# A change to a kernel

A Trainium2 kernel in raw Bass. Each change is traced through the code before it is run; then its result is given, and at the end why.

## The inputs

From the reference program:

~~~python
kernel_name = 'mk_adaln_d4_jaxref_r8_7465a9'
~~~

The reference program's inputs, by name, type and shape:

~~~text
L0_attn_hidden_states: float32 [1, 2048, 128]
L0_attn_w_dec_attn: float32 [128, 128]
L0_attn_w_out: float32 [128, 256]
L0_attn_b_out: float32 [128]
L0_ffn_w_r1: float32 [128, 32]
L0_ffn_b_r1: float32 [32]
L0_ffn_w_r2: float32 [32, 8]
L0_ffn_b_r2: float32 [8]
L0_ffn_w_h1: float32 [128, 32]
L0_ffn_b_h1: float32 [32]
L0_ffn_w_h2: float32 [32, 1]
L0_ffn_b_h2: float32 [1]
L0_ffn_expert_w1: float32 [8, 256, 64]
L0_ffn_expert_b1: float32 [8, 64]
L0_ffn_expert_w2: float32 [8, 64, 384]
L0_ffn_expert_b2: float32 [8, 384]
L0_ffn_w_s1: float32 [256, 64]
L0_ffn_b_s1: float32 [64]
L0_ffn_w_s2: float32 [64, 384]
L0_ffn_b_s2: float32 [384]
L0_ffn_shared_weight: float32 []
L0_ffn_w_f1: float32 [128, 256]
L0_ffn_b_f1: float32 [256]
L0_ffn_w_f2: float32 [256, 128]
L0_ffn_b_f2: float32 [128]
L0_ffn_integration_weight: float32 [128]
L0_ffn_mu: float32 [128]
L0_c: float32 [1, 128]
L0_wmod: float32 [128, 768]
L1_attn_w_qkv: float32 [384, 128]
L1_attn_w_out: float32 [128, 128]
L1_attn_b_out: float32 [128]
L1_attn_proj: float32 [8, 16, 128]
L1_ffn_w_in: float32 [512, 128]
L1_ffn_w_out: float32 [128, 256]
L1_ffn_w1: float32 [512, 128]
L1_ffn_w2: float32 [8, 128, 256]
L1_ffn_wg: float32 [2, 128]
L1_ffn_we: float32 [8, 128]
L1_ffn_gb: float32 [2]
L1_ffn_eb: float32 [8]
L1_c: float32 [1, 128]
L1_wmod: float32 [128, 768]
L2_attn_WQ: float32 [16, 8, 128]
L2_attn_WK: float32 [16, 8, 128]
L2_attn_WV: float32 [16, 8, 128]
L2_attn_WO: float32 [128, 128]
L2_attn_gamma: float32 [128]
L2_attn_beta: float32 [128]
L2_ffn_router_weight: float32 [128, 16]
L2_ffn_gate_up_proj: float32 [16, 128, 128]
L2_ffn_gate_up_proj_bias: float32 [16, 128]
L2_ffn_down_proj: float32 [16, 64, 128]
L2_ffn_down_proj_bias: float32 [16, 128]
L2_c: float32 [1, 128]
L2_wmod: float32 [128, 768]
L3_attn_Wz: float32 [128, 128]
L3_attn_bz: float32 [128]
L3_attn_Wx: float32 [128, 128]
L3_attn_bx: float32 [128]
L3_attn_WB: float32 [128, 16]
L3_attn_bB: float32 [16]
L3_attn_WC: float32 [128, 16]
L3_attn_bC: float32 [16]
L3_attn_Wdt: float32 [128, 128]
L3_attn_bdt: float32 [128]
L3_attn_A_log: float32 [128, 16]
L3_attn_Wout: float32 [128, 128]
L3_attn_bout: float32 [128]
L3_ffn_gate_w: float32 [128, 8]
L3_ffn_w1: float32 [8, 128, 512]
L3_ffn_w3: float32 [8, 128, 512]
L3_ffn_w2: float32 [8, 512, 128]
L3_c: float32 [1, 128]
L3_wmod: float32 [128, 768]
~~~

## The kernel

This version passes the check below. Parts that the changes do not touch are left out, as marked.

~~~python
import numpy as np
import concourse.bass as bass
from concourse import mybir
F32 = mybir.dt.float32
BF16 = mybir.dt.bfloat16
U32 = mybir.dt.uint32
ALU = mybir.AluOpType
ACT = mybir.ActivationFunctionType
AX = mybir.AxisListType
S, D, NT, NC, W = 2048, 128, 16, 4, 512
SPEC = [
    ("c0", [("ident", 128), ("mask", 128), ("mask0", 128), ("block", 128), ("iota", 16), ("ind", 16), ("ccol", 4)]),
    ("a0", [("wdec", 128), ("w1o", 128), ("w2o", 128), ("brow0", 128)]),
    ("f0", [("wr1", 32), ("br1", 1), ("wr2", 8), ("br2", 8), ("wh1", 32), ("bh1", 1), ("wh2", 1), ("bh2", 1),
            ("ew1", 1024), ("eb1", 4), ("ew2", 1536), ("eb2a", 384), ("eb2b", 384), ("ws1", 128), ("bs1", 1),
            ("ws2", 384), ("sw", 1), ("wf1", 256), ("bf1", 2), ("wf2", 256), ("bf2", 1), ("iw", 1), ("mu", 1)]),
    ("l1", [("wv1", 128), ("wo1", 128), ("bo1", 128), ("win", 512), ("wou", 256), ("w11", 512), ("w21", 2048),
            ("wge", 10), ("bge", 10)]),
    ("l2", [("wq", 128), ("wqs", 128), ("wk", 128), ("wks", 128), ("wvr", 1024), ("wo2", 128), ("gam", 1), ("bet", 1),
            ("rw", 16), ("gup", 2048), ("gb", 8), ("ub", 8), ("dwn", 1024), ("dbn", 128)]),
    ("l3", [("wz", 128), ("bz", 1), ("wx", 128), ("bx", 1), ("wbc", 32), ("bbc", 32), ("wdt", 128), ("bdt", 1),
            ("alog", 16), ("wo3", 128), ("bo3", 128), ("gw", 8)]),
]
TEMP = [("wmod", 4 * 768), ("wqkv", 24 * 128), ("proj", 8 * 128)]
GROUP_COLS = {g: sum(n for _, n in items) for g, items in SPEC}
NG = {"L0A": 0, "L0F": 1, "L1A": 2, "L1F": 3, "L2A": 4, "L2F": 5, "L3A": 6, "L3F": 7}
class Tok:
    def __init__(self, key, n, t):
        self.key, self.n, self.t = key, n, t
class Buf:
    def __init__(self, ap, w=()):
        self.ap, self.w = ap, list(w)
class Op:
    def __init__(self, alts, deps, queued=None):
        self.alts, self.deps, self.queued = alts, deps, queued
class Queues:
    ENG = ["PE", "ACT", "DVE", "POOL", "SP"]
    LAT = {"PE": 200, "ACT": 180, "DVE": 150, "POOL": 160, "SP": 0}
    def __init__(self):
        self.items = {e: [] for e in self.ENG}
        self.count = {}
        self.known = {e: {} for e in self.ENG}
        self.free = {e: 0.0 for e in self.ENG}
        self.tset = None
        self.warm = 0.0
    def start(self, alt, deps):
        eng, _, _, tset, _ = alt
# ... lines 48 to 51 left out
    def emit(self, alt, deps):
        eng, fn, cost, tset, dma = alt
# ... lines 54 to 56 left out
        if eng == "PE":
# ... lines 58 to 60 left out
            self.warm += cost + slow
            cost += slow
        need = {}
        for d in deps:
            if self.known[eng].get(d.key, 0) < d.n:
                need[d.key] = max(need.get(d.key, 0), d.n)
        self.known[eng].update(need)
        key, by = (dma, 16) if dma else (eng, 1)
        self.count[key] = self.count.get(key, 0) + by
        self.items[eng].append((sorted(need.items()), fn, key, by))
        self.free[eng] = t + (50 if dma else cost)
        return Tok(key, self.count[key], t + cost + (0 if dma else self.LAT[eng]))
class Slots:
    def __init__(self, bufs):
        self.bufs, self.promised, self.n, self.line = list(bufs), 0, len(bufs), []
    def take(self, k):
        self.bufs.sort(key=lambda b: max([x.t for x in b.w], default=0))
        out, self.bufs = self.bufs[:k], self.bufs[k:]
        return out
    def give(self, b, toks):
        b.w = list(toks)
        self.bufs.append(b)
class Strand:
    def __init__(self, pri, gen):
        self.pri, self.gen, self.value, self.done = pri, gen, None, False
        self.step(None)
    def step(self, val):
        try:
            self.req = self.gen.send(val)
        except StopIteration as e:
            self.done, self.value, self.req = True, e.value, None
def run(queues, streams):
    live = [Strand(pri, g) for pri, g in enumerate(streams)]
    while True:
        live = [s for s in live if not s.done]
        if not live:
            return
        best = None
        for s in live:
            req = s.req
            if isinstance(req, Op):
                alt = min(req.alts, key=lambda a: queues.start(a, req.deps) + a[2])
                k = (queues.start(alt, req.deps), s.pri)
                if best is None or k[0] < best[0][0] - 1 or (abs(k[0] - best[0][0]) <= 1 and k[1] < best[0][1]):
                    best = (k, s, alt)
                continue
            got = None
            if req[0] == "take" and len(req[1].bufs) >= req[2]:
                got = req[1].take(req[2])
            elif req[0] == "reserve":
                if s not in req[1].line:
                    req[1].line.append(s)
                if req[1].line[0] is s and req[1].n - req[1].promised >= req[2]:
                    req[1].line.pop(0)
                    req[1].promised += req[2]
                    got = True
            elif req[0] == "until" and req[1]():
                got = True
            elif req[0] == "spawn":
                got = [Strand(s.pri, g) for g in req[1]]
                live += got
            elif req[0] == "join" and all(x.done for x in req[1]):
                got = [x.value for x in req[1]]
            if got is not None:
                best = (None, s, got)
                break
        assert best is not None, ("stuck", [(s.pri, s.req[0], s.req[2:]) for s in live])
        k, s, what = best
        if k is not None and s.req.queued:
            s.req.queued()
        s.step(what if k is None else queues.emit(what, s.req.deps))
def par(gens, wide):
    todo, out = iter(enumerate(gens)), {}
    def worker():
        for i, g in todo:
            out[i] = yield from g
    hands = yield ("spawn", [worker() for _ in range(wide)])
    yield ("join", hands)
    return [out[i] for i in sorted(out)]
SETS = {"Gelu": ("gelu",), "Tanh": ("exp", "gelu"), "Exp": ("exp", "lnexp"), "Ln": ("lnexp",), "Sqrt": ("sqrt",)}
def width(ap):
    n = 1
    for k in ap.shape[1:]:
        n *= k
    return n
def build(nc, x_d, cs_d, w3_d, pk, temps, out_d):
    from contextlib import ExitStack
    ctx = ExitStack()
    with ctx:
        def sb(name, shape, dt=F32):
            return ctx.enter_context(nc.sbuf_tensor(name, shape, dt))
        Q = Queues()
        G = {g: sb("g_" + g, [128, n]) for g, n in GROUP_COLS.items()}
        V = {}
# ... lines 155 to 159 left out
        xs = sb("xs", [128, NT, D])
# ... lines 161 to 166 left out
        NTILE = 34
        tiles = sb("tiles", [128, NTILE * W])
        CQ = sb("CQ", [128, 16, 128])
        GR = sb("GR", [128, 8, 128])
        mc = sb("mc", [128, 24])
        pc = sb("pc", [128, 64])
        Acol = sb("Acol", [128, 16])
        brow2 = sb("brow2", [128, 128])
        identb = sb("identb", [128, 128], BF16)
        oneb = sb("oneb", [128, W], BF16)
        zerob = sb("zerob", [128, W], BF16)
        gwt = sb("gwt", [128, 128])
        carry2 = sb("carry2", [128, NC, 8])
        carry3 = sb("carry3", [128, NC, 16])
        sm = [sb(f"sm{c}", [128, 620]) for c in range(NC)]
        sm0 = [sb(f"sma{i}", [128, 12]) for i in range(NT)]
        smu = [sb(f"smu{c}", [128, 32], U32) for c in range(NC)]
        ohb_sb = sb("ohb", [128, W], BF16)
        psum = [ctx.enter_context(nc.psum_tensor(f"ps{i}", [128, W], F32)) for i in range(8)]
        PS = Slots([Buf(p[:, :]) for p in psum])
        TL = Slots([Buf(tiles[:, i * W:(i + 1) * W]) for i in range(NTILE)])
        SR = Slots([Buf(s) for s in S_buf])
        MK = Slots([Buf(mask_sb[:, :, :])])
        R3 = Slots([])
        VX = Slots([Buf(v[:, :, :, :]) for v in vext])
        def PEop(fn, cost, deps):
            return Op([("PE", fn, cost, None, None)], deps)
        def MM(chains, deps, passes=4, zero=True):
            cost = 0
            for out, prods in chains:
                cost += sum(passes * width(r) / 2.4 + 3 for _, r in prods)
            def fn(e):
                for out, prods in chains:
                    for i, (l, r) in enumerate(prods):
                        last = e.matmul(out, l, r, start=(i == 0), stop=(i == len(prods) - 1))
                return last
            return PEop(fn, cost, deps)
        def MMadd(prods, deps, stop=False, start=False):
            cost = sum(4 * width(r) / 2.4 + 3 for _, _, r in prods)
            def fn(e):
                for i, (o, l, r) in enumerate(prods):
                    last = e.matmul(o, l, r, start=start and i == 0, stop=stop and i == len(prods) - 1)
                return last
            return PEop(fn, cost, deps)
        def MMsum(prods, deps, left):
            at = []
            def queued():
                at.append(left[0])
                left[0] -= 1
            def fn(e):
                for i, (o, l, r) in enumerate(prods):
                    last = e.matmul(o, l, r, start=at[0] == left[1] and i == 0, stop=at[0] == 1 and i == len(prods) - 1)
                return last
            return Op([("PE", fn, sum(4 * width(r) / 2.4 + 3 for _, _, r in prods), None, None)], deps, queued)
        def TR(pairs, deps):
            def fn(e):
                for o, i in pairs:
                    last = e.transpose(o, i, V["ident"])
                return last
            return PEop(fn, len(pairs) * 107, deps)
        def AC(out, in_, func, deps, bias=0.0, scale=1.0, accum=None):
            f = getattr_act(func)
            def fn(e):
                if accum is not None:
                    return e.activation(out, in_, f, bias=bias, scale=scale, accum_out=accum)
                return e.activation(out, in_, f, bias=bias, scale=scale)
            cost = 70 + width(out) / 1.2 + 93 * (sum(not isinstance(x, float) for x in (bias, scale)) + (accum is not None))
            return Op([("ACT", fn, cost, SETS.get(func), None)], deps)
        def vec(fn, out, deps, eng, n=None, rate=1.0):
            n = n or width(out)
            c = {"DVE": 68 + rate * n / 0.96, "POOL": 120 + n * (3.5 if rate < 1 else 2.15)}
            return Op([(g, fn, c[g], None, None) for g in eng], deps)
        def TS(out, a, s1, s2, op0, op1, deps, eng=("DVE",), rate=1.0):
            if op1 is None:
                return vec(lambda e: e.tensor_scalar(out, a, s1, None, op0), out, deps, eng, rate=rate)
            return vec(lambda e: e.tensor_scalar(out, a, s1, s2, op0, op1), out, deps, eng, rate=rate)
        def TT(out, a, b, op, deps, eng=("DVE",)):
            return vec(lambda e: e.tensor_tensor(out, a, b, op), out, deps, eng)
        def STT(out, a, s, b, op0, op1, deps):
            return vec(lambda e: e.scalar_tensor_tensor(out=out, in0=a, scalar=s, in1=b, op0=op0, op1=op1),
                       out, deps, ("DVE",))
        def CP(out, a, deps, eng=("DVE",)):
            return vec(lambda e: e.tensor_copy(out, a), out, deps, eng)
        def EV(out, a, deps):
            return Op([("ACT", lambda e: e.activation(out, a, ACT.Copy), 60 + width(out) / 1.2, None, None),
                       ("DVE", lambda e: e.tensor_copy(out, a), 68 + width(out) / 0.96, None, None)], deps)
        def RED(out, a, op, deps, negate=False):
            return vec(lambda e: e.tensor_reduce(out, a, AX.X, op, negate=negate), a, deps, ("DVE",))
        def many(fns, n, deps, eng=("DVE",)):
            def fn(e):
                for f in fns:
                    last = f(e)
                return last
            return Op([(g, fn, len(fns) * (70 if g == "DVE" else 120) + n * (1.04 if g == "DVE" else 2.0), None, None)
                       for g in eng], deps)
        def DMA(out, in_, key, deps, size):
            return Op([("SP", lambda e: e.dma_start(out, in_), 2000 + size / 180.0, None, key)], deps)
        BOTH = ("DVE", "POOL")
        take = lambda pool, k=1: ("take", pool, k)
        load = {}
        done = {}
        xt = [None] * NC
        hTt, Vt = [None] * NC, [None] * NC
        L0A_last = []
        c2t, c3t = {}, {}
        def tile4(b):
            return b.rearrange("p (t n) -> p t n", t=4)
        def tl(ap, i):
            return ap[:, i * 128:(i + 1) * 128]
        tbase = {}
        at = 0
# ... lines 278 to 280 left out
        NTEMP = -(-at // W)
        wmod = tiles[:, 0:3072].rearrange("p (l n) -> p l n", l=4)
        wqkv = tiles[0:16, 3072:6144].rearrange("p (h n) -> p h n", h=24)
        proj = tiles[0:16, 6144:7168].rearrange("p (h n) -> p h n", h=8)
        def loads():
            tmp = TL.take(NTEMP)
            xv = x_d.rearrange("a (n p) d -> p (a n) d", p=128)
            load["c0"] = yield DMA(G["c0"][:, :], pk["c0"], "d_c0", [], 128 * 4 * GROUP_COLS["c0"])
            xt[0] = [(yield DMA(xs[:, 0:4, :], xv[:, 0:4, :], "d_x0", [], 1 << 18))]
            load["wmod"] = yield DMA(tiles[:, 0:3072], temps["wmod"], "d_wmod", [], 128 * 4 * 3072)
            load["a0"] = yield DMA(G["a0"][:, :], pk["a0"], "d_a0", [], 128 * 4 * GROUP_COLS["a0"])
            for c in range(1, NC):
                xt[c] = [(yield DMA(xs[:, 4 * c:4 * c + 4, :], xv[:, 4 * c:4 * c + 4, :], f"d_x{c}", [], 1 << 18))]
            load["f0"] = yield DMA(G["f0"][:, :], pk["f0"], "d_f0", [], 128 * 4 * GROUP_COLS["f0"])
            a = yield DMA(tiles[0:16, 3072:6144], temps["wqkv"], "d_wqkv", [], 16 * 4 * 3072)
            b = yield DMA(tiles[0:16, 6144:7168], temps["proj"], "d_proj", [], 16 * 4 * 1024)
            load["qkv"] = [a, b]
            for g in ("l1", "l2", "l3"):
                load[g] = yield DMA(G[g][:, :], pk[g], "d_" + g, [], 128 * 4 * GROUP_COLS[g])
            load["tmp"] = tmp
        def prep():
# ... lines 302 to 305 left out
            a = yield vec(lambda e: e.memset(oneb[:, :], 1.0), oneb[:, :], [], ("DVE",))
            done["oneb"] = a
            a = yield vec(lambda e: e.memset(zerob[:, :], 0.0), zerob[:, :], [], ("DVE",))
            done["zerob"] = a
            done["vones"] = []
            for v in vext:
                a = yield vec(lambda e, v=v: e.memset(v[:, :, :, 16:17], 1.0), v[:, :, :, 16], [], ("POOL",))
                done["vones"].append(a)
            a = yield vec(lambda e: e.memset(pc[:, 0:1], -0.5), pc[:, 0:1], [], ("POOL",))
            done["half"] = a
            a = yield AC(pc[:, 4:8], V["ccol"], "Tanh", [lc], scale=0.5)
            a = yield STT(pc[:, 8:12], pc[:, 4:8], 1.0, V["ccol"], ALU.add, ALU.mult, [a])
            a = yield TS(pc[:, 12:16], pc[:, 8:12], 0.5, None, ALU.mult, None, [a])
            sc = pc[:, 12:16]
            (b,) = yield take(PS)
            t = yield MM([(b.ap[:, 6 * l + s:6 * l + s + 1], [(wmod[:, l, 128 * s:128 * s + 128], sc[:, l:l + 1])])
                          for l in range(4) for s in range(6)], [a, lw] + b.w)
            t2 = yield CP(mc[:, :], b.ap[:, 0:24], [t])
            mc3 = mc[:, :].rearrange("p (l s) -> p l s", l=4)
            t3 = yield TS(mc3[:, :, 1:5:3], mc3[:, :, 1:5:3], 1.0, None, ALU.add, None, [t2])
            done["mc"] = t3
# ... lines 327 to 346 left out
            GA = lambda l: GR[:, l, :]
            GB = lambda l: GR[:, 4 + l, :]
# ... lines 349 to 396 left out
            l3 = load["l3"]
            t1 = yield AC(Acol[:, :], V["alog"], "Exp", [l3])
            t2 = yield TS(Acol[:, :], Acol[:, :], -1.0, None, ALU.mult, None, [t1])
            t3 = yield TS(V["wo3"], V["wo3"], 0.5, None, ALU.mult, None, [l3], BOTH)
            t3 = yield TT(V["wo3"], V["wo3"], GA(3), ALU.mult, [t3, ga], BOTH)
            t4 = yield TT(V["bo3"], V["bo3"], GA(3), ALU.mult, [l3, ga], BOTH)
            t5 = yield TS(V["bz"], V["bz"], 0.5, None, ALU.mult, None, [l3], BOTH)
            done["L3A"] = [t2, t3, t4, t5]
            t6 = yield TS(GB(3), GB(3), 0.5, None, ALU.mult, None, [gb], BOTH)
            done["L3F"] = [t6, l3]
        ring = {}
        def stream3():
            yield ("until", lambda: "l3" in load)
            for c in range(NC):
                for e in range(8):
                    (b,) = yield take(R3)
                    t = yield DMA(b.ap, w3_d[e], b.sem, b.w, 128 * 4 * 1536)
                    ring[c, e] = (b, t)
        def norm(c, k, deps):
            l, half = divmod(k, 2)
            st = sm[c][:, 0:24].rearrange("p (t n) -> p t n", t=4)
            mv = sm[c][:, 24:32].rearrange("p (t n) -> p t n", t=4)
            rs = sm[c][:, 32:36]
            a = yield many([lambda e, i=i: e.bn_stats(st[:, i, :], xs[:, 4 * c + i, :]) for i in range(4)], 512, xt[c])
            a = yield many([lambda e, i=i: e.bn_aggr(mv[:, i, :], st[:, i, :]) for i in range(4)], 104, [a])
            b = yield TS(rs, mv[:, :, 1], 1e-5, None, ALU.add, None, [a], ("POOL",))
            b = yield TT(rs, rs, pc[:, 0:1].broadcast_to([128, 4]), ALU.pow, [b, done["half"]], ("POOL",))
            (xn,) = yield take(TL)
            t = yield many([lambda e, i=i: e.tensor_scalar(tl(xn.ap, i), xs[:, 4 * c + i, :], mv[:, i, 0:1], rs[:, i:i + 1],
                                                           ALU.subtract, ALU.mult) for i in range(4)], 512, [b] + xn.w)
            (p,) = yield take(PS)
            t2 = yield TR([(tl(p.ap, i), tl(xn.ap, i)) for i in range(4)], [t, load["c0"]] + p.w)
            TL.give(xn, [t2])
            if deps is None:
                dst, w = hT0[:, c * W:(c + 1) * W], []
                h = Buf(dst)
            else:
                (h,) = yield take(TL)
                dst, w = h.ap, h.w
            o = 6 * l + 3 * half
            t3 = yield AC(dst, p.ap, "Identity", [t2, done["mc"]] + w, bias=mc[:, o:o + 1], scale=mc[:, o + 1:o + 2])
            PS.give(p, [t3])
            return h, t3, t
        def topk(c, E, lg, t):
            s = sm[c]
            mx = s[:, 100:132].rearrange("p (t n) -> p t n", t=4)
            ix = smu[c][:, :].rearrange("p (t n) -> p t n", t=4)
            ixf = s[:, 132:140].rearrange("p (t n) -> p t n", t=4)
            w = s[:, 140:148].rearrange("p (s t) -> p s t", s=2)
            oh = s[:, 160:160 + 8 * E].rearrange("p (t s n) -> p t s n", t=4, s=2)
            a = yield many([lambda e, i=i: e.max(mx[:, i, :], lg[:, i, :]) for i in range(4)], 4 * E, [t])
            b = yield many([lambda e, i=i: e.max_index(ix[:, i, :], mx[:, i, :], lg[:, i, :]) for i in range(4)], 8 * E, [a])
            b = yield CP(ixf, ix[:, :, 0:2], [b])
            io = V["iota"][:, 0:E].unsqueeze(1).broadcast_to([128, 4, E])
            o0 = yield TT(oh[:, :, 0, :], io, ixf[:, :, 0:1].broadcast_to([128, 4, E]), ALU.is_equal, [b])
            o1 = yield TT(oh[:, :, 1, :], io, ixf[:, :, 1:2].broadcast_to([128, 4, E]), ALU.is_equal, [b])
            a = yield TT(w[:, 1, :], mx[:, :, 1], mx[:, :, 0], ALU.subtract, [a])
            a = yield AC(w[:, 1, :], w[:, 1, :], "Exp", [a])
            d = yield TS(w[:, 0, :], w[:, 1, :], 1.0, None, ALU.add, None, [a])
            d = yield vec(lambda e: e.reciprocal(w[:, 0, :], w[:, 0, :]), w[:, 0, :], [d], ("DVE",))
            d = yield TT(w[:, 1, :], w[:, 1, :], w[:, 0, :], ALU.mult, [d])
            return oh, w, [o0, o1, d]
        def weights(c, E, oh, w, ts):
            s = sm[c]
            se = s[:, 300:300 + 4 * E].rearrange("p (t n) -> p t n", t=4)
            s2 = s[:, 364:364 + 4 * E].rearrange("p (t n) -> p t n", t=4)
            a = yield TT(se, oh[:, :, 0, :], w[:, 0, :].unsqueeze(2).broadcast_to([128, 4, E]), ALU.mult, ts)
            b = yield TT(s2, oh[:, :, 1, :], w[:, 1, :].unsqueeze(2).broadcast_to([128, 4, E]), ALU.mult, ts)
            a = yield TT(se, se, s2, ALU.add, [a, b])
            return se, a
        def project_out(c, a, t, w, ws):
            (p,) = yield take(PS)
            t2 = yield MM([(tl(p.ap, i), [(tl(a, i), w)]) for i in range(4)], t + ws + p.w)
            xc = xs[:, 4 * c:4 * c + 4, :]
            t3 = yield TT(xc, tile4(p.ap), xc, ALU.add, [t2] + xt[c])
            PS.give(p, [t3])
            xt[c] = [t3]
            return t2
# ... lines 475 to 482 left out
        def bias_rows(c, row, t):
            xc = xs[:, 4 * c:4 * c + 4, :]
            a = yield TT(xc, xc, row.unsqueeze(1).broadcast_to([128, 4, 128]), ALU.add, t + xt[c], ("POOL",))
            xt[c] = [a]
        def L0A(c):
# ... lines 488 to 507 left out
            def qtile(i):
# ... lines 509 to 545 left out
                for j0 in range(0, nk, 4):
# ... lines 547 to 552 left out
                    pr = [(tl(PT.ap, j - j0), Vp[:, j, :]) for j in js]
                    def fn(e, pr=pr, first=j0 == 0, fin=js[-1] == nk - 1, o=o):
                        for q, (a, b) in enumerate(pr):
                            x = e.matmul(o, a, b, start=first and q == 0, stop=fin and q == len(pr) - 1)
                        return x
# ... lines 558 to 569 left out
            a = yield TT(tile4(Bt.ap), tile4(Bt.ap), GR[:, 0, :].unsqueeze(1).broadcast_to([128, 4, 128]), ALU.mult,
                         [a, done["G0"]], BOTH)
            xc = xs[:, 4 * c:4 * c + 4, :]
            a = yield TT(xc, xc, tile4(Bt.ap), ALU.add, [a] + xt[c], BOTH)
            TL.give(Bt, [a])
            xt[c] = [a]
            TL.promised -= 8
            L0A_last.append(last + outs)
            if len(L0A_last) == NC:
                after = [t for ts in L0A_last for t in ts]
                for i in range(3):
                    R3.give(Buf(early[:, 3 * i * W:3 * (i + 1) * W]), after)
                    R3.bufs[-1].sem = f"r3_{i}"
                for i in range(9, 16):
                    TL.give(Buf(early[:, i * W:(i + 1) * W]), after)
                TL.n += 7
        def L0F(c):
            (mk,) = yield take(MK)
            yield ("reserve", TL, 23)
            yield ("until", lambda: "f0c" in done and "identb" in done and "gcol" in done)
            lf = load["f0"]
            fc = done["f0c"]
            I, tI, _ = yield from norm(c, 1, [])
            s = sm[c]
            (p,) = yield take(PS)
            t = yield MM([(p.ap[0:32, :], [(V["wr1"], I.ap)])], [tI, lf] + p.w)
# ... lines 596 to 614 left out
            tm = {}
            def mask(k, m):
                if True:
                    (p,) = yield take(PS)
# ... lines 619 to 816 left out
                t = yield TT(tile4(B.ap), tile4(p.ap), V["block"].unsqueeze(1).broadcast_to([128, 4, 128]), ALU.mult, [t] + B.w)
# ... lines 818 to 842 left out
        def L1F(c):
# ... lines 844 to 878 left out
            tse = yield TT(pe, pe, den.unsqueeze(2).broadcast_to([128, 4, 8]), ALU.mult, [t, d])
            def swiglu(wt, j):
                ps = yield take(PS, 2)
                t1 = yield MM([(ps[0].ap, [(wt[:, 128 * j:128 * j + 128], h.ap)])], [th, l1] + ps[0].w)
# ... lines 883 to 904 left out
            PS.give(p, [t])
            def routed(i, tx=t):
                xi = xs[:, 4 * c + i, :]
                for half in range(2):
# ... lines 909 to 998 left out
        def L2F(c):
# ... lines 1000 to 1009 left out
            oh, w, ts = yield from topk(c, 16, lg, t)
            se, tse = yield from weights(c, 16, oh, w, ts)
            (p,) = yield take(PS)
            t = yield TR([(tl(p.ap[0:16, :], i), se[:, i, :]) for i in range(4)], [tse] + p.w)
            (sT,) = yield take(TL)
            tsT = yield EV(sT.ap[0:16, :], p.ap[0:16, :], [t] + sT.w)
            PS.give(p, [tsT])
            wt = done["L2F"]
            (Y,) = yield take(PS)
            def fn(e):
                e.matmul(Y.ap, zerob[0:1, 0:128], zerob[0:1, :], start=True, stop=False)
                for i in range(4):
                    x = e.matmul(tl(Y.ap, i), tl(sT.ap[0:16, :], i), V["dbn"][0:16, :], start=False, stop=False)
                return x
            t = yield PEop(fn, 1100, [tsT, done["zerob"]] + wt + Y.w)
            TL.give(sT, [t])
            gu = V["gup"].rearrange("p (e f a) -> p e f a", e=16, a=2)
            dw = V["dwn"].rearrange("p (k n) -> p k n", k=8)
            tY = t
            def expert(m):
                ps = yield take(PS, 3)
                t1 = yield MM([(ps[0].ap, [(gu[:, 2 * m:2 * m + 2, :, 0], h.ap)])], [th, l2] + ps[0].w)
                t2 = yield MM([(ps[1].ap, [(gu[:, 2 * m:2 * m + 2, :, 1], h.ap)])], [th, l2] + ps[1].w)
                (g, T, u, x) = yield take(TL, 4)
                t3 = yield CP(x.ap.rearrange("p (t a n) -> p t a n", t=4, a=2),
                              se[:, :, 2 * m:2 * m + 2].unsqueeze(3).broadcast_to([128, 4, 2, 64]), [tse] + x.w, BOTH)
                t3 = yield TR([(tl(ps[2].ap, i), tl(x.ap, i)) for i in range(4)], [t3] + ps[2].w)
                TL.give(x, [t3])
                a = yield TS(g.ap, ps[0].ap, V["gb"][:, m:m + 1], 7.0, ALU.add, ALU.min, [t1, l2] + g.w)
                PS.give(ps[0], [a])
                b = yield AC(u.ap, ps[1].ap, "Identity", [t2] + wt + u.w, bias=V["ub"][:, m:m + 1])
                PS.give(ps[1], [b])
                b = yield TS(u.ap, u.ap, -6.0, 8.0, ALU.max, ALU.min, [b], BOTH, rate=0.5)
                a2 = yield AC(T.ap, g.ap, "Tanh", [a] + T.w, scale=0.851)
                b = yield TT(u.ap, u.ap, ps[2].ap, ALU.mult, [b, t3])
                PS.give(ps[2], [b])
                a = yield STT(g.ap, T.ap, 1.0, g.ap, ALU.add, ALU.mult, [a2])
                TL.give(T, [a])
                a = yield TT(g.ap, g.ap, u.ap, ALU.mult, [a, b], BOTH)
                TL.give(u, [a])
                t = yield MMsum([(tl(Y.ap, i), tl(g.ap, i), dw[:, m, :]) for i in range(4)], [a, tY] + wt, left)
                TL.give(g, [t])
                return t2, t
# ... lines 1053 to 1061 left out
        def L3A(c):
# ... lines 1063 to 1119 left out
            TL.give(dx, [x[1] for x in rr])
            t = max((x[2] for x in rr), key=lambda x: x.n)
            t = yield STT(tz.ap, tz.ap, 1.0, Y.ap, ALU.add, ALU.mult, [t, tzt])
            PS.give(Y, [t])
            t = yield from project_out(c, tz.ap, [t], V["wo3"], wt)
            TL.give(tz, [t])
            TL.promised -= 12
        def L3F(c):
            yield ("reserve", TL, 13)
            yield ("until", lambda: "L3F" in done)
            wt = done["L3F"]
            h, th, tx = yield from norm(c, 7, [])
            s = sm[c]
            (p,) = yield take(PS)
            t = yield MM([(p.ap[:, 8 * i:8 * i + 8], [(tl(h.ap, i), V["gw"])]) for i in range(4)], [th] + wt + p.w)
            lg = s[:, 52:84].rearrange("p (t n) -> p t n", t=4)
            t = yield CP(lg, p.ap[:, 0:32].rearrange("p (t n) -> p t n", t=4), [t])
            PS.give(p, [t])
            oh, w, ts = yield from topk(c, 8, lg, t)
            se, tse = yield from weights(c, 8, oh, w, ts)
            (acc,) = yield take(TL)
            tacc = [[] for _ in range(4)]
            def expert(e):
                yield ("until", lambda: (c, e) in ring)
                rb, tr = ring[c, e]
                w1, w3 = rb.ap[:, 0:512], rb.ap[:, 512:1024]
                w2 = rb.ap[:, 1024:1536].rearrange("p (f n) -> p f n", f=4)
                hid, tH = [], []
                for f in range(4):
                    ps = yield take(PS, 2)
                    t1 = yield MM([(ps[0].ap, [(tl(w1, f), h.ap)])], [th, tr] + ps[0].w)
                    t2 = yield MM([(ps[1].ap, [(tl(w3, f), h.ap)])], [th, tr] + ps[1].w)
                    (T, u) = yield take(TL, 2)
                    a = yield AC(T.ap, ps[0].ap, "Tanh", [t1] + T.w, scale=0.5)
                    b = yield EV(u.ap, ps[1].ap, [t2] + u.w)
                    PS.give(ps[1], [b])
                    a = yield STT(T.ap, T.ap, 1.0, ps[0].ap, ALU.add, ALU.mult, [a])
                    PS.give(ps[0], [a])
                    a = yield TT(T.ap, T.ap, u.ap, ALU.mult, [a, b], BOTH)
                    TL.give(u, [a])
                    hid.append(T)
                    tH.append(a)
                (p,) = yield take(PS)
                t = yield MM([(tl(p.ap, i), [(tl(hid[f].ap, i), w2[:, f, :]) for f in range(4)]) for i in range(4)], tH + [tr] + p.w)
                R3.give(rb, [t])
                for q in hid:
                    TL.give(q, [t])
                free = []
                yield ("until", lambda: turn[0] == e)
                for i in range(4):
                    ai = tl(acc.ap, i)
                    if e == 0:
                        tacc[i] = yield TS(ai, tl(p.ap, i), se[:, i, e:e + 1], None, ALU.mult, None, [t, tse] + acc.w)
                    else:
                        tacc[i] = yield STT(ai, tl(p.ap, i), se[:, i, e:e + 1], ai, ALU.mult, ALU.add, [t, tse, tacc[i]])
                    free.append(tacc[i])
                turn[0] += 1
                PS.give(p, free)
                return t2
            turn = [0]
            t2 = yield from par([expert(e) for e in range(8)], 2)
            TL.give(h, t2)
            a = yield TT(tile4(acc.ap), tile4(acc.ap), GR[:, 7, :].unsqueeze(1).broadcast_to([128, 4, 128]), ALU.mult, tacc + wt, BOTH)
            xc = xs[:, 4 * c:4 * c + 4, :]
            a = yield TT(xc, xc, tile4(acc.ap), ALU.add, [a] + xt[c], BOTH)
            TL.give(acc, [a])
            ov = out_d.rearrange("a (n p) d -> p (a n) d", p=128)
            yield DMA(ov[:, 4 * c:4 * c + 4, :], xc, "d_out", [a], 1 << 18)
            TL.promised -= 13
        decay = sb("decay_sb", [128, 1])
        def consts():
            load["decay"] = yield DMA(decay[:, :], pk["decay"], "d_decay", [], 512)
        def chunk(c):
            for layer in (L0A, L0F, L1A, L1F, L2A, L2F, L3A, L3F):
                if layer is L2A:
                    yield ("until", lambda: "decay" in load)
                yield from layer(c)
        run(Q, [chunk(c) for c in range(NC)] + [loads(), prep(), stream3(), consts()])
        sems = {k: ctx.enter_context(nc.semaphore("s_" + k)) for k in Q.count}
        block = ctx.enter_context(nc.Block())
        def play(name, eng):
            for waits, fn, key, by in Q.items[name]:
                for k, n in waits:
                    eng.wait_ge(sems[k], n)
                fn(eng).then_inc(sems[key], by)
        @block.sync
        def _(eng):
            play("SP", eng)
            eng.wait_ge(sems["d_out"], Q.count["d_out"])
        @block.tensor
        def _(eng):
            play("PE", eng)
        @block.scalar
        def _(eng):
            play("ACT", eng)
        @block.vector
        def _(eng):
            play("DVE", eng)
        @block.gpsimd
        def _(eng):
            play("POOL", eng)
FUNCS = {"Sqrt": ACT.Sqrt, "Relu": ACT.Relu, "Gelu": ACT.Gelu, "Tanh": ACT.Tanh, "Exp": ACT.Exp, "Ln": ACT.Ln, "Abs": ACT.Abs, "Identity": ACT.Identity}
def getattr_act(name):
    return FUNCS[name]
def _laid_out(d):
    f = np.float32
    col = lambda a: np.asarray(a, f).reshape(-1, 1)
    rows = lambda a: np.broadcast_to(np.asarray(a, f).reshape(1, -1), (128, np.asarray(a).size))
    A = {k: np.asarray(v) for k, v in d.items()}
    p = np.arange(128)
    out = {}
    out["ident"] = np.eye(128, dtype=f)
    out["mask"] = np.where(p[None, :] < p[:, None], 0.0, -1e30).astype(f)
    m0 = out["mask"].copy()
    m0[0, 0] = 0.0
    out["mask0"] = m0
    out["block"] = (p[None, :] // 32 == p[:, None] // 32).astype(f)
    out["iota"] = np.broadcast_to(np.arange(16, dtype=f), (128, 16))
    out["ind"] = (p[:, None] // 8 == np.arange(16)[None, :]).astype(f)
    out["ccol"] = np.concatenate([col(A[f"L{l}_c"]) for l in range(4)], 1)
    out["wdec"] = A["L0_attn_w_dec_attn"]
    out["w1o"] = A["L0_attn_w_out"][:, :128].T
    out["w2o"] = A["L0_attn_w_out"][:, 128:].T
    out["brow0"] = rows(A["L0_attn_b_out"])
    F = lambda n: A["L0_ffn_" + n]
    out["wr1"], out["br1"], out["wr2"], out["br2"] = F("w_r1"), col(F("b_r1")), F("w_r2"), rows(F("b_r2"))
    out["wh1"], out["bh1"], out["wh2"], out["bh2"] = F("w_h1"), col(F("b_h1")), F("w_h2"), np.broadcast_to(col(F("b_h2")), (128, 1))
    w = F("expert_w1").reshape(8, 2, 128, 64)
    out["ew1"] = w.transpose(2, 1, 0, 3).reshape(128, 1024)
# ... lines 1249 to 1264 left out
    F = lambda n: A["L1_ffn_" + n]
# ... lines 1266 to 1270 left out
    F = lambda n: A["L2_attn_" + n]
# ... lines 1272 to 1278 left out
    F = lambda n: A["L2_ffn_" + n]
# ... lines 1280 to 1285 left out
    F = lambda n: A["L3_attn_" + n]
# ... lines 1287 to 1305 left out
    F = lambda n: A["L3_ffn_" + n]
# ... lines 1307 to 1320 left out
def kernel(**inputs):
# ... lines 1322 to 1325 left out
    ap = {k: nc.dram_tensor(k, a.shape, F32, kind="ExternalInput").ap() for k, a in arrays.items()}
    out = nc.dram_tensor("out", (1, S, D), F32, kind="ExternalOutput").ap()
# ... lines 1328 to 1333 left out
~~~

## The check

Each version is built for the chip and then run in the instruction-level simulator with its race detector on. The run must end, and the outputs must be finite and agree with the reference within bounds. A version can fail by a data race, a semaphore race, a deadlock, NaN or inf, wrong values, a read of memory that it has not written, or a refusal by the build. The simulator fills memory that was never written with NaN and refuses most reads of bytes that still belong to an earlier tile.

## Change 1, to the kernel above

~~~diff
--- before.py
+++ after.py
@@ -8,8 +8,9 @@
 ACT = mybir.ActivationFunctionType
 AX = mybir.AxisListType
 S, D, NT, NC, W = 2048, 128, 16, 4, 512
+NJ = (2 * W + 8 * 127) // 128
 SPEC = [
-    ("c0", [("ident", 128), ("mask", 128), ("mask0", 128), ("block", 128), ("iota", 16), ("ind", 16), ("ccol", 4)]),
+    ("c0", [("ident", 128), ("mask", 128), ("mask0", 128), ("block", 128), ("iota", 16), ("ind", 16), ("ccol", 4), ("pio", 1)]),
     ("a0", [("wdec", 128), ("w1o", 128), ("w2o", 128), ("brow0", 128)]),
     ("f0", [("wr1", 32), ("br1", 1), ("wr2", 8), ("br2", 8), ("wh1", 32), ("bh1", 1), ("wh2", 1), ("bh2", 1),
             ("ew1", 1024), ("eb1", 4), ("ew2", 1536), ("eb2a", 384), ("eb2b", 384), ("ws1", 128), ("bs1", 1),
@@ -68,7 +69,7 @@
         key, by = (dma, 16) if dma else (eng, 1)
         self.count[key] = self.count.get(key, 0) + by
         self.items[eng].append((sorted(need.items()), fn, key, by))
-        self.free[eng] = t + (50 if dma else cost)
+        self.free[eng] = t + (cost if not dma else 1050 if eng == "POOL" else 50)
         return Tok(key, self.count[key], t + cost + (0 if dma else self.LAT[eng]))
 class Slots:
     def __init__(self, bufs):
@@ -174,7 +175,7 @@
         brow2 = sb("brow2", [128, 128])
         identb = sb("identb", [128, 128], BF16)
         oneb = sb("oneb", [128, W], BF16)
-        zerob = sb("zerob", [128, W], BF16)
+        zerob = sb("zerob", [128, 128], BF16)
         gwt = sb("gwt", [128, 128])
         carry2 = sb("carry2", [128, NC, 8])
         carry3 = sb("carry3", [128, NC, 16])
@@ -182,6 +183,12 @@
         sm0 = [sb(f"sma{i}", [128, 12]) for i in range(NT)]
         smu = [sb(f"smu{c}", [128, 32], U32) for c in range(NC)]
         ohb_sb = sb("ohb", [128, W], BF16)
+        trib = sb("trib", [128, 128], BF16)
+        edge = sb("edge", [128, 16])
+        smb = [sb(f"smb{c}", [128, 64], BF16) for c in range(NC)]
+        slot = [sb(f"slot{c}", [128, 24], U32) for c in range(NC)]
+        sx = [nc.dram_tensor(f"sx{c}", (NJ * 128, D), F32, kind="Internal").ap() for c in range(NC)]
+        so = [nc.dram_tensor(f"so{c}", (NJ * 128, D), F32, kind="Internal").ap() for c in range(NC)]
         psum = [ctx.enter_context(nc.psum_tensor(f"ps{i}", [128, W], F32)) for i in range(8)]
         PS = Slots([Buf(p[:, :]) for p in psum])
         TL = Slots([Buf(tiles[:, i * W:(i + 1) * W]) for i in range(NTILE)])
@@ -261,6 +268,12 @@
                        for g in eng], deps)
         def DMA(out, in_, key, deps, size):
             return Op([("SP", lambda e: e.dma_start(out, in_), 2000 + size / 180.0, None, key)], deps)
+        def GATHER(out, rows, ix, key, deps, size):
+            return Op([("POOL", lambda e: e.indirect_dma_start(out, None, rows, bass.IndirectOffsetOnAxis(ap=ix, axis=0)),
+                        3000 + size / 250.0, None, key)], deps)
+        def SCATTER(rows, ix, in_, key, deps, size):
+            return Op([("POOL", lambda e: e.indirect_dma_start(rows, bass.IndirectOffsetOnAxis(ap=ix, axis=0), in_, None),
+                        3000 + size / 250.0, None, key)], deps)
         BOTH = ("DVE", "POOL")
         take = lambda pool, k=1: ("take", pool, k)
         load = {}
@@ -313,6 +326,18 @@
                 done["vones"].append(a)
             a = yield vec(lambda e: e.memset(pc[:, 0:1], -0.5), pc[:, 0:1], [], ("POOL",))
             done["half"] = a
+            a = yield TS(trib[:, :], V["mask"], 0.0, None, ALU.is_lt, None, [lc])
+            a = yield TT(trib[:, :], trib[:, :], V["ident"], ALU.subtract, [a])
+            b = yield TS(edge[:, :], V["iota"], 128.0, None, ALU.mult, None, [lc])
+            done["route"] = [a, b]
+            (z,) = yield take(TL)
+            a = yield vec(lambda e: e.memset(z.ap[:, 0:128], 0.0), z.ap[:, 0:128], z.w, ("DVE",))
+            done["blank"] = []
+            for c in range(NC):
+                t = yield DMA(sx[c].rearrange("(p n) d -> p n d", n=NJ), z.ap[:, 0:128].unsqueeze(1).broadcast_to([128, NJ, 128]),
+                              f"d_z{c}", [a], NJ << 16)
+                done["blank"].append(t)
+            TL.give(z, done["blank"])
             a = yield AC(pc[:, 4:8], V["ccol"], "Tanh", [lc], scale=0.5)
             a = yield STT(pc[:, 8:12], pc[:, 4:8], 1.0, V["ccol"], ALU.add, ALU.mult, [a])
             a = yield TS(pc[:, 12:16], pc[:, 8:12], 0.5, None, ALU.mult, None, [a])
@@ -404,15 +429,7 @@
             done["L3A"] = [t2, t3, t4, t5]
             t6 = yield TS(GB(3), GB(3), 0.5, None, ALU.mult, None, [gb], BOTH)
             done["L3F"] = [t6, l3]
-        ring = {}
-        def stream3():
-            yield ("until", lambda: "l3" in load)
-            for c in range(NC):
-                for e in range(8):
-                    (b,) = yield take(R3)
-                    t = yield DMA(b.ap, w3_d[e], b.sem, b.w, 128 * 4 * 1536)
-                    ring[c, e] = (b, t)
-        def norm(c, k, deps):
+        def norm(c, k, deps, keep=False):
             l, half = divmod(k, 2)
             st = sm[c][:, 0:24].rearrange("p (t n) -> p t n", t=4)
             mv = sm[c][:, 24:32].rearrange("p (t n) -> p t n", t=4)
@@ -426,7 +443,8 @@
                                                            ALU.subtract, ALU.mult) for i in range(4)], 512, [b] + xn.w)
             (p,) = yield take(PS)
             t2 = yield TR([(tl(p.ap, i), tl(xn.ap, i)) for i in range(4)], [t, load["c0"]] + p.w)
-            TL.give(xn, [t2])
+            if not keep:
+                TL.give(xn, [t2])
             if deps is None:
                 dst, w = hT0[:, c * W:(c + 1) * W], []
                 h = Buf(dst)
@@ -436,7 +454,7 @@
             o = 6 * l + 3 * half
             t3 = yield AC(dst, p.ap, "Identity", [t2, done["mc"]] + w, bias=mc[:, o:o + 1], scale=mc[:, o + 1:o + 2])
             PS.give(p, [t3])
-            return h, t3, t
+            return (h, t3, t, xn, t2) if keep else (h, t3, t)
         def topk(c, E, lg, t):
             s = sm[c]
             mx = s[:, 100:132].rearrange("p (t n) -> p t n", t=4)
@@ -577,12 +595,12 @@
             L0A_last.append(last + outs)
             if len(L0A_last) == NC:
                 after = [t for ts in L0A_last for t in ts]
-                for i in range(3):
+                for i in range(4):
                     R3.give(Buf(early[:, 3 * i * W:3 * (i + 1) * W]), after)
                     R3.bufs[-1].sem = f"r3_{i}"
-                for i in range(9, 16):
+                for i in range(12, 16):
                     TL.give(Buf(early[:, i * W:(i + 1) * W]), after)
-                TL.n += 7
+                TL.n += 4
         def L0F(c):
             (mk,) = yield take(MK)
             yield ("reserve", TL, 23)
@@ -1017,11 +1035,11 @@
             wt = done["L2F"]
             (Y,) = yield take(PS)
             def fn(e):
-                e.matmul(Y.ap, zerob[0:1, 0:128], zerob[0:1, :], start=True, stop=False)
+                e.matmul(Y.ap, zerob[0:1, :], oneb[0:1, :], start=True, stop=False)
                 for i in range(4):
                     x = e.matmul(tl(Y.ap, i), tl(sT.ap[0:16, :], i), V["dbn"][0:16, :], start=False, stop=False)
                 return x
-            t = yield PEop(fn, 1100, [tsT, done["zerob"]] + wt + Y.w)
+            t = yield PEop(fn, 1100, [tsT, done["zerob"], done["oneb"]] + wt + Y.w)
             TL.give(sT, [t])
             gu = V["gup"].rearrange("p (e f a) -> p e f a", e=16, a=2)
             dw = V["dwn"].rearrange("p (k n) -> p k n", k=8)
@@ -1124,67 +1142,146 @@
             t = yield from project_out(c, tz.ap, [t], V["wo3"], wt)
             TL.give(tz, [t])
             TL.promised -= 12
+        def places(c, oh, ts):
+            s = sm[c]
+            ohf = s[:, 160:224]
+            a = yield CP(smb[c][:, :], ohf, ts)
+            (p,) = yield take(PS)
+            def fn(e):
+                b = smb[c]
+                e.matmul(p.ap[:, 0:64], trib[:, :], b[:, :], start=True, stop=False)
+                for k in range(1, 8):
+                    e.matmul(p.ap[:, 8 * k:64], oneb[:, 0:128], b[:, 0:64 - 8 * k], start=False, stop=k == 7)
+                for k in range(8):
+                    x = e.matmul(p.ap[:, 64:72], oneb[:, 0:128], b[:, 8 * k:8 * k + 8], start=k == 0, stop=k == 7)
+                return x
+            t = yield PEop(fn, 16 * 64, [a, done["oneb"]] + done["route"] + p.w)
+            more = s[:, 300:332].rearrange("p (e n) -> p e n", e=8)
+            rows, end, first = s[:, 332:340], s[:, 340:348], s[:, 348:356]
+            a = yield TT(more, p.ap[:, 64:72].unsqueeze(2).broadcast_to([128, 8, 4]),
+                         edge[:, 0:4].unsqueeze(1).broadcast_to([128, 8, 4]), ALU.is_gt, [t])
+            a = yield RED(rows, more, ALU.add, [a])
+            a = yield TS(rows, rows, 128.0, None, ALU.mult, None, [a])
+            a = yield vec(lambda e: e.tensor_tensor_scan(end, oneb[:, 0:8], rows, 0.0, ALU.mult, ALU.add), end, [a], ("DVE",))
+            b = yield TT(first, end, rows, ALU.subtract, [a])
+            at = s[:, 364:428].rearrange("p (g n) -> p g n", g=8)
+            b = yield TT(at, p.ap[:, 0:64].rearrange("p (g n) -> p g n", g=8), first.unsqueeze(1).broadcast_to([128, 8, 8]),
+                         ALU.add, [b])
+            PS.give(p, [b])
+            b = yield TT(at, at, ohf.rearrange("p (g n) -> p g n", g=8), ALU.mult, [b])
+            b = yield RED(s[:, 356:364], at, ALU.add, [b])
+            b = yield CP(slot[c][:, 0:8], s[:, 356:364], [b])
+            over = s[:, 490:490 + 8 * NJ].rearrange("p (j n) -> p j n", j=NJ)
+            a = yield TT(over, end.unsqueeze(1).broadcast_to([128, NJ, 8]), edge[:, 0:NJ].unsqueeze(2).broadcast_to([128, NJ, 8]),
+                         ALU.is_le, [a])
+            a = yield RED(s[:, 428:428 + NJ], over, ALU.add, [a])
+            a = yield TS(s[:, 428:428 + NJ], s[:, 428:428 + NJ], 7.0, 128.0, ALU.min, ALU.mult, [a])
+            a = yield TS(slot[c][:, 8:8 + NJ], s[:, 428:428 + NJ], V["pio"], None, ALU.add, None, [a])
+            return b, a
         def L3F(c):
             yield ("reserve", TL, 13)
             yield ("until", lambda: "L3F" in done)
             wt = done["L3F"]
-            h, th, tx = yield from norm(c, 7, [])
+            h, th, tx, xn, txn = yield from norm(c, 7, [], keep=True)
             s = sm[c]
             (p,) = yield take(PS)
             t = yield MM([(p.ap[:, 8 * i:8 * i + 8], [(tl(h.ap, i), V["gw"])]) for i in range(4)], [th] + wt + p.w)
+            TL.give(h, [t])
             lg = s[:, 52:84].rearrange("p (t n) -> p t n", t=4)
             t = yield CP(lg, p.ap[:, 0:32].rearrange("p (t n) -> p t n", t=4), [t])
             PS.give(p, [t])
             oh, w, ts = yield from topk(c, 8, lg, t)
-            se, tse = yield from weights(c, 8, oh, w, ts)
-            (acc,) = yield take(TL)
-            tacc = [[] for _ in range(4)]
-            def expert(e):
-                yield ("until", lambda: (c, e) in ring)
-                rb, tr = ring[c, e]
+            tpl, twx = yield from places(c, oh, ts)
+            ring = {}
+            def stream():
+                for j in range(NJ):
+                    (b,) = yield take(R3)
+                    t = yield GATHER(b.ap, w3_d.rearrange("e p n -> (e p) n"), slot[c][:, 8 + j:9 + j], b.sem, [twx] + b.w, 128 * 4 * 1536)
+                    ring[j] = (b, t)
+            land = yield take(TL, 4)
+            XT, tXT, out = {}, {}, {}
+            def rows():
+                for g in range(8):
+                    t = yield SCATTER(sx[c], slot[c][:, g:g + 1], tl(xn.ap, g // 2), f"d_s{c}", [tpl, tx, done["blank"][c]], 1 << 16)
+                TL.give(xn, [t, txn])
+                for q in range(4):
+                    n = min(4, NJ - 4 * q)
+                    ld = land[q].ap[:, 0:128 * n]
+                    t2 = yield DMA(ld.rearrange("p (j d) -> p j d", j=n),
+                                   sx[c][512 * q:512 * q + 128 * n].rearrange("(j p) d -> p j d", p=128), f"d_l{c}{q}", [t] + land[q].w, n << 16)
+                    land[q].t = t2
+                o = 6 * 3 + 3
+                for q in range(4):
+                    n = min(4, NJ - 4 * q)
+                    (p,) = yield take(PS)
+                    t = yield TR([(tl(p.ap, i), tl(land[q].ap, i)) for i in range(n)], [land[q].t] + p.w)
+                    TL.give(land[q], [t])
+                    (x,) = yield take(TL)
+                    t = yield AC(x.ap[:, 0:128 * n], p.ap[:, 0:128 * n], "Identity", [t, done["mc"]] + x.w,
+                                 bias=mc[:, o:o + 1], scale=mc[:, o + 1:o + 2])
+                    PS.give(p, [t])
+                    XT[q], tXT[q] = x, t
+            left = {q: min(4, NJ - 4 * q) for q in range(4)}
+            hold = {q: [] for q in range(4)}
+            tout = {q: [] for q in range(4)}
+            back = []
+            def expert(j):
+                q, i = divmod(j, 4)
+                yield ("until", lambda: j in ring and q in XT)
+                rb, tr = ring[j]
                 w1, w3 = rb.ap[:, 0:512], rb.ap[:, 512:1024]
                 w2 = rb.ap[:, 1024:1536].rearrange("p (f n) -> p f n", f=4)
-                hid, tH = [], []
-                for f in range(4):
-                    ps = yield take(PS, 2)
-                    t1 = yield MM([(ps[0].ap, [(tl(w1, f), h.ap)])], [th, tr] + ps[0].w)
-                    t2 = yield MM([(ps[1].ap, [(tl(w3, f), h.ap)])], [th, tr] + ps[1].w)
-                    (T, u) = yield take(TL, 2)
-                    a = yield AC(T.ap, ps[0].ap, "Tanh", [t1] + T.w, scale=0.5)
-                    b = yield EV(u.ap, ps[1].ap, [t2] + u.w)
-                    PS.give(ps[1], [b])
-                    a = yield STT(T.ap, T.ap, 1.0, ps[0].ap, ALU.add, ALU.mult, [a])
-                    PS.give(ps[0], [a])
-                    a = yield TT(T.ap, T.ap, u.ap, ALU.mult, [a, b], BOTH)
-                    TL.give(u, [a])
-                    hid.append(T)
-                    tH.append(a)
+                x = tl(XT[q].ap, i)
+                ps = yield take(PS, 2)
+                t1 = yield MM([(tl(ps[0].ap, f), [(tl(w1, f), x)]) for f in range(4)], [tXT[q], tr] + ps[0].w)
+                t2 = yield MM([(tl(ps[1].ap, f), [(tl(w3, f), x)]) for f in range(4)], [tXT[q], tr] + ps[1].w)
+                hold[q].append(t2)
+                if len(hold[q]) == left[q]:
+                    TL.give(XT[q], hold[q])
+                (T,) = yield take(TL)
+                a = yield AC(T.ap, ps[0].ap, "Tanh", [t1] + T.w, scale=0.5)
+                a = yield STT(T.ap, T.ap, 1.0, ps[0].ap, ALU.add, ALU.mult, [a])
+                PS.give(ps[0], [a])
+                a = yield TT(T.ap, T.ap, ps[1].ap, ALU.mult, [a, t2])
+                PS.give(ps[1], [a])
                 (p,) = yield take(PS)
-                t = yield MM([(tl(p.ap, i), [(tl(hid[f].ap, i), w2[:, f, :]) for f in range(4)]) for i in range(4)], tH + [tr] + p.w)
+                t = yield MM([(p.ap[:, 0:128], [(tl(T.ap, f), w2[:, f, :]) for f in range(4)])], [a, tr] + p.w)
                 R3.give(rb, [t])
-                for q in hid:
-                    TL.give(q, [t])
-                free = []
-                yield ("until", lambda: turn[0] == e)
-                for i in range(4):
-                    ai = tl(acc.ap, i)
-                    if e == 0:
-                        tacc[i] = yield TS(ai, tl(p.ap, i), se[:, i, e:e + 1], None, ALU.mult, None, [t, tse] + acc.w)
-                    else:
-                        tacc[i] = yield STT(ai, tl(p.ap, i), se[:, i, e:e + 1], ai, ALU.mult, ALU.add, [t, tse, tacc[i]])
-                    free.append(tacc[i])
-                turn[0] += 1
-                PS.give(p, free)
-                return t2
-            turn = [0]
-            t2 = yield from par([expert(e) for e in range(8)], 2)
-            TL.give(h, t2)
-            a = yield TT(tile4(acc.ap), tile4(acc.ap), GR[:, 7, :].unsqueeze(1).broadcast_to([128, 4, 128]), ALU.mult, tacc + wt, BOTH)
-            xc = xs[:, 4 * c:4 * c + 4, :]
-            a = yield TT(xc, xc, tile4(acc.ap), ALU.add, [a] + xt[c], BOTH)
-            TL.give(acc, [a])
+                TL.give(T, [t])
+                if q not in out:
+                    out[q] = None
+                    (out[q],) = yield take(TL)
+                yield ("until", lambda: out[q] is not None)
+                a = yield TT(tl(out[q].ap, i), p.ap[:, 0:128], GR[:, 7, :], ALU.mult, [t] + wt + out[q].w)
+                PS.give(p, [a])
+                tout[q].append(a)
+                if len(tout[q]) == left[q]:
+                    n = left[q]
+                    t = yield DMA(so[c][512 * q:512 * q + 128 * n].rearrange("(j p) d -> p j d", p=128),
+                                  out[q].ap[:, 0:128 * n].rearrange("p (j d) -> p j d", j=n), f"d_o{c}{q}", tout[q], n << 16)
+                    TL.give(out[q], [t])
+                    back.append(t)
+            feed = yield ("spawn", [stream(), rows()])
+            yield from par([expert(j) for j in range(NJ)], 3)
+            yield ("join", feed)
+            r = yield take(TL, 2)
+            got = []
+            for i in range(4):
+                tt = []
+                for k in range(2):
+                    tt.append((yield GATHER(tl(r[k].ap, i), so[c], slot[c][:, 2 * i + k:2 * i + k + 1], f"d_g{c}{i}{k}", back + r[k].w, 1 << 16)))
+                got.append(tt)
+            fin = []
+            for i in range(4):
+                xi = xs[:, 4 * c + i, :]
+                a = xt[c]
+                for k in range(2):
+                    a = [(yield STT(xi, tl(r[k].ap, i), w[:, k, i:i + 1], xi, ALU.mult, ALU.add, [got[i][k]] + a))]
+                fin += a
+            for k in range(2):
+                TL.give(r[k], fin)
             ov = out_d.rearrange("a (n p) d -> p (a n) d", p=128)
-            yield DMA(ov[:, 4 * c:4 * c + 4, :], xc, "d_out", [a], 1 << 18)
+            yield DMA(ov[:, 4 * c:4 * c + 4, :], xs[:, 4 * c:4 * c + 4, :], "d_out", fin, 1 << 18)
             TL.promised -= 13
         decay = sb("decay_sb", [128, 1])
         def consts():
@@ -1194,7 +1291,7 @@
                 if layer is L2A:
                     yield ("until", lambda: "decay" in load)
                 yield from layer(c)
-        run(Q, [chunk(c) for c in range(NC)] + [loads(), prep(), stream3(), consts()])
+        run(Q, [chunk(c) for c in range(NC)] + [loads(), prep(), consts()])
         sems = {k: ctx.enter_context(nc.semaphore("s_" + k)) for k in Q.count}
         block = ctx.enter_context(nc.Block())
         def play(name, eng):
@@ -1237,6 +1334,7 @@
     out["iota"] = np.broadcast_to(np.arange(16, dtype=f), (128, 16))
     out["ind"] = (p[:, None] // 8 == np.arange(16)[None, :]).astype(f)
     out["ccol"] = np.concatenate([col(A[f"L{l}_c"]) for l in range(4)], 1)
+    out["pio"] = col(p)
     out["wdec"] = A["L0_attn_w_dec_attn"]
     out["w1o"] = A["L0_attn_w_out"][:, :128].T
     out["w2o"] = A["L0_attn_w_out"][:, 128:].T
~~~

### Trace

1. Hunks in order.
- `NJ` is new; `c0` gains `pio` (1 column); `free` is charged 1050 for a POOL DMA.
- `zerob` shrinks from 512 to 128 columns. New: `trib`, `edge`, `smb`, `slot`, and DRAM `sx`, `so`.
- `GATHER` and `SCATTER` are added on POOL.
- `prep` builds `trib` and `edge` and zeroes `sx[c]` through a TL tile, on semaphores `d_z{c}`.
- `stream3` and the global `ring` go; `norm` gains `keep`.
- R3 gets 4 buffers instead of 3, TL 4 late tiles instead of 7.
- The L2F opening matmul uses `oneb` as moving operand.
- `places` is new and `L3F` is rewritten with `d_s`, `d_l`, `d_o` and `d_g` semaphores. `_laid_out` gains `pio`.

2. Is 15 tiles enough? NJ = (1024 + 1016)//128 = 15. A chunk has 512 tokens and 2 choices, so 1024 rows over 8 experts. The sum of ceilings is at most floor((1024 + 8·127)/128) = 15. One expert receives at most 512 rows, so four edges 0, 128, 256, 384 count its tiles. The highest slot is below 1920 = NJ·128, so no index leaves `sx` or `so`.

3. `trib`: `mask` is -1e30 where column ≥ row, so `is_lt 0` gives 1 there. Subtracting `ident` leaves 1 where column > row. As the stationary operand, output row m sums partitions p < m: an exclusive rank. The values 0 and 1 are exact in bf16.

4. PSUM bits in `places`. The first matmul starts columns 0:64. For k = 1 it adds `b[:, 0:56]` into 8:64; for k = 7 it adds `b[:, 0:8]` into 56:64. Group g thus receives the totals of all earlier groups. Then `start=k == 0` on 64:72 clears the bank's written bits while 0:64 is finished. The Trainium skill's PSUM page says the clear touches bits and not data, so 0:64 keeps its sums and 64:72 accumulates over k = 1..7. Does `stop` covering only 56:64 matter? That page says the last-matmul flag has no effect on hardware; the `Y` chains in L2F likewise stop on their last block only.

5. Slot arithmetic. `oh` is (t s n) with 8 experts, so group g = 2t+s and `ohf` has 64 columns. `end` is the running sum of `rows`, and `first = end - rows`. `at` is rank plus first, masked by the one-hot and reduced: one slot per group, no repeats. For tile j, `over` counts experts with end ≤ 128j, capped at 7, then times 128 plus `pio`. Index range is 0..1023, the rows of the flattened `w3_d`. Scratch ranges 300:364, 364:428, 428:443 and 490:610 fit in 620 and are disjoint; `w` at 140:148 is not overwritten.

6. Operand legality. The TTs in `places` read at most one PSUM tensor each. `TT(T.ap, T.ap, ps[1].ap...)` and the STT have one PSUM input and go to DVE only. The TT into `out[q]` has one. POOL gets only SBUF index columns and DMAs. `TS(slot..., V["pio"])` uses an fp32 [128,1] scalar. Nothing breaks a rule stated by the Trainium skill.

7. Who writes the new operands before the first read? `oneb` and `route` are waited on by the PE op; every DVE reader of `edge` or `oneb` descends from that op's token. `smb` is written by the CP that waits `ts`, and the PE op waits on that CP. `_laid_out` writes `out["pio"]`; the packing lines are left out.

8. `sx`: could a padding row be read as NaN? `sx[c]` viewed as 128 × 15 rows is zeroed completely. The scatters wait on `done["blank"][c]`, `tpl` and `tx`. Unfilled rows stay 0, become the bias column after the Identity, and their outputs are never gathered. `so` rows: the q blocks write 512, 512, 512 and 384 rows, 1920 in all. This closes on the full coverage of both buffers.

9. Semaphore `d_s{c}`: eight scatters in flight add 16 each. The only token waited is the last, n = 128, which requires all eight in full. The scatters go to distinct rows, so their lack of mutual order is harmless by address. Whether the detector resolves indirect destinations by actual rows is not printed; this remains a risk rather than a finding.

10. Other semaphores. `d_l{c}{q}`, `d_o{c}{q}` and `d_g{c}{i}{k}` are used once each; `d_l10` does not collide with `d_l1`. `r3_i` is reused, but a new gather waits `b.w`, the PE token of a reader that itself waited for the previous gather. There are 16 `d_l`, 16 `d_o`, 32 `d_g`, 4 `d_s` and 4 `d_z`: 72 new names, leaving room beside the few dozen printed others.

11. Reads back from DRAM. The loads wait the last scatter. The final gathers come after `par` and `join`, with `back` holding four store tokens. Each expert appends to `tout[q]`, and the one reaching 4 (3 for q = 3) issues the store. All 15 finish before the gathers, so `back` is complete.

12. Tile lifetimes. `xn` is returned with the scatter token and the transpose token; `h` with the router matmul, its only reader now. `XT[q]` returns after all its `t2` tokens, which follow the `t1` matmuls on PE. `out[q]` returns on its store. `T` is given after the second product.

13. Can slots deadlock? L3F reserves 13. Peak: four `land`/`XT` tiles, three `T`, and two `out` (the three workers span at most two q), about 9; early on `xn` plus four `land` is 5. At the end `r` needs 2. PSUM: an expert takes two atomically, returns both, then takes one, and holds none while waiting for R3. An R3 holder waits only for XT or PSUM, which others release without R3. `early` splits into columns 0:12W for R3 and 12W:16W for TL, with `TL.n += 4` matching. No printed reservation exceeds 23, below 34.

14. The `z` tile in `prep` is taken without reservation. At that point `loads` holds its NTEMP tiles, the first ones, taken in its opening step. `z` is returned as soon as its DMAs are emitted. The chunks' `norm` needs `done["half"]`, set just before, so little of TL can be held; the start of L0A is left out.

15. `zerob` at 128 columns: in L2F it is stationary [1,128] against `oneb` [1,512], a zero product over the whole bank, and the `done["oneb"]` wait is added. Left-out lines could use a wider slice; no printed line does.

16. Values. Scatter g reads token block g//2; gather `2*i + k` pairs with `w[:, k, i:i+1]`, laid out (s t). `GR[:, 7, :]`, with its 0.5 folded in, multiplies once, before the weights, which is linear. The affine on `XT` uses `mc` at o = 21, the same columns `norm` uses for k = 7. SBUF growth is about 450 bytes per partition; the total cannot be formed.

17. Weighing: no printed line leads to a certain fault. The riskiest new access is the scatter into `sx[c]` followed by the strided loads, closed by `[t] + land[q].w` with t at 128. Residual risk lies in detector treatment of the unordered scatters and in unseen uses of `zerob`. The forecast is a pass.

Verdict before the run: it passes the check (chance of passing: 72 in 100).

### Result

The version passed the check.

## Why change 1 passed

A near version failed with a semaphore race:

~~~text
SemaphoreRace: Activation (I-5827) waits for semaphore $152 s_d_o1 >= 16, which can be met by SP (I-108) (incremented it to 16) and also by SP (I-110) (incremented it to 32): on hardware the wait may pass after either.
~~~

From that version to this one:

~~~diff
--- before.py
+++ after.py
@@ -1259,5 +1259,5 @@
                     n = left[q]
                     t = yield DMA(so[c][512 * q:512 * q + 128 * n].rearrange("(j p) d -> p j d", p=128),
-                                  out[q].ap[:, 0:128 * n].rearrange("p (j d) -> p j d", j=n), f"d_o{c}", tout[q], n << 16)
+                                  out[q].ap[:, 0:128 * n].rearrange("p (j d) -> p j d", j=n), f"d_o{c}{q}", tout[q], n << 16)
                     TL.give(out[q], [t])
                     back.append(t)
@@ -1265,11 +1265,11 @@
             yield from par([expert(j) for j in range(NJ)], 3)
             yield ("join", feed)
-            t = max(back, key=lambda x: x.n)
             r = yield take(TL, 2)
+            got = []
             for i in range(4):
                 tt = []
                 for k in range(2):
-                    tt.append((yield GATHER(tl(r[k].ap, i), so[c], slot[c][:, 2 * i + k:2 * i + k + 1], f"d_g{c}{i}{k}", [t] + r[k].w, 1 << 16)))
-                back.append(tt)
+                    tt.append((yield GATHER(tl(r[k].ap, i), so[c], slot[c][:, 2 * i + k:2 * i + k + 1], f"d_g{c}{i}{k}", back + r[k].w, 1 << 16)))
+                got.append(tt)
             fin = []
             for i in range(4):
@@ -1277,5 +1277,5 @@
                 a = xt[c]
                 for k in range(2):
-                    a = [(yield STT(xi, tl(r[k].ap, i), w[:, k, i:i + 1], xi, ALU.mult, ALU.add, [back[4 + i][k]] + a))]
+                    a = [(yield STT(xi, tl(r[k].ap, i), w[:, k, i:i + 1], xi, ALU.mult, ALU.add, [got[i][k]] + a))]
                 fin += a
             for k in range(2):
~~~

The near version broke on the way back through `so[c]`. Each chunk issues four stores on SP, and `TL.give(out[q], [t])` hands each staging tile to its next writer with that store's token alone.

In the near version all four stores used `f"d_o{c}"`. The message shows the result: an Activation instruction waited for `s_d_o1 >= 16` while SP I-108 and SP I-110 could both raise that semaphore. The waiter is likely the next user of a returned `out[q]` tile; the message does not name its buffer. The rule comes from the message and agrees with the Trainium skill's DMA page: a DMA's increments arrive in parts from up to 16 engines, so with two in flight on one semaphore an intermediate count does not identify which one landed.

Here `f"d_o{c}{q}"` gives each store its own semaphore, raised once, so 16 has one source. The final gathers then wait on every store through `back + r[k].w`; one token picked by `max` would no longer cover the others.

`d_s{c}` is still shared by eight scatters, but the only token of it kept for a wait is the last, at 128, which needs all eight in full.

On a chip. No chip run of this version is shown, and a pass in the simulator leaves that open.

The trace in hindsight. The forecast was right. Step 10 decided it, by noting that `d_o{c}{q}` is "used once each"; step 11 completes it with the four tokens in `back`.

Two statements in step 13 are false. "the three workers span at most two q": nothing keeps workers together, so one may lag; three active experts can keep three `out` tiles, and 4 + 3 + 3 = 10 still fits 13. "An R3 holder waits only for XT or PSUM": it also takes TL tiles for `T` and `out[q]` (`out` after `R3.give`), covered by the reservation. Step 10's count of 72 new names is also one short: the fourth R3 buffer adds `r3_3`, which makes 73; the conclusion about room is unaffected.

The pass settles, for the simulator, step 9's doubt about unordered scatters and step 15's about unseen `zerob` slices. Steps 7, 14 and 15 rested partly on left-out lines.

To carry over. When several DMAs that may be in flight together share a semaphore, check every token kept for a wait, including those passed on with a returned buffer: a count identifies what landed only if every increment it leaves out is ordered after the wait or after the increments it counts. When the semaphore is split per DMA, check that the reader waits on all of them.
